# A change to a kernel

A Trainium2 kernel in Tile for eight cores. Each change is traced through the code before it is run; then its result is given, and at the end why.

## The inputs

From the reference program:

~~~python
kernel_name = 'mk_seq_postln_d1_jaxref_r8_4d3ddc'
~~~

The reference program's inputs, by name, type and shape, before any split over the cores:

~~~text
L0_attn_x: bfloat16 [16, 512, 128]
L0_attn_Wq: bfloat16 [128, 128]
L0_attn_Wk: bfloat16 [128, 128]
L0_attn_Wv: bfloat16 [128, 128]
L0_attn_Wo: bfloat16 [128, 128]
L0_attn_bo: bfloat16 [128]
L0_ffn_gamma: bfloat16 [128]
L0_ffn_beta: bfloat16 [128]
L0_ffn_Wg: bfloat16 [8, 128]
L0_ffn_W1: bfloat16 [8, 128, 512]
L0_ffn_b1: bfloat16 [8, 512]
L0_ffn_W2: bfloat16 [8, 512, 128]
L0_ffn_b2: bfloat16 [8, 128]
~~~

## The kernel

This version passes the check below.

~~~python
from contextlib import ExitStack
import ml_dtypes
import numpy as np
import concourse.bass as bass
import concourse.tile as tile
from concourse import mybir
from concourse.libnrt import (
    PhysicalAddress,
    get_dma_mask_from_physical,
    logical_to_physical_core_id,
)
BF = mybir.dt.bfloat16
F32 = mybir.dt.float32
ALU = mybir.AluOpType
ACT = mybir.ActivationFunctionType
AX = mybir.AxisListType
ET = mybir.EngineType
_N_CORES = 8
EPS = 1e-5
NB, S, D = 2, 512, 128
H, HD = 16, 8
E, F = 8, 512
def input_shard_spec():
    return {"L0_attn_x": (("core_a", "core_b", "hbm"), None, None)}
def _const_tables():
    p = np.arange(128)
    ident = np.eye(128, dtype=np.float32)
    maskv = (p[:, None] // 32 == np.arange(32)[None, :] // 8).astype(np.float32)
    tri = (np.arange(32)[None, :] >= p[:, None] % 32).astype(np.float32)
    maskk = np.repeat(((p[:, None] % 32) // 8 == np.arange(4)[None, :]), 32, axis=1).astype(np.float32)
    return np.concatenate([ident, maskk, maskv, tri], axis=1).astype(ml_dtypes.bfloat16)
UNITS = [[0]] + [[i, 16 - i] for i in range(1, 8)] + [[8]]
STEPS = [(kbs, pr) for kbs in UNITS for pr in range(2)]
SCALE = float(1.0 / np.sqrt(8.0))
def kernel(tc: tile.TileContext, ins: dict, outs: list) -> None:
    nc = tc.nc
    cbf_d = nc.inline_tensor(_const_tables(), name="cbf")
    with ExitStack() as ctx:
        _body(tc, nc, ctx, ins, outs[0], cbf_d)
def _body(tc, nc, ctx, ins, out, cbf_d):
    x = ins["L0_attn_x"]
    V, P, A, T = nc.vector, nc.gpsimd, nc.scalar, nc.tensor
    const = ctx.enter_context(tc.sbuf_pool(name="const", bufs=1))
    work = ctx.enter_context(tc.sbuf_pool(name="work", bufs=2))
    ptp = ctx.enter_context(tc.sbuf_pool(name="ptp", bufs=9))
    hp = ctx.enter_context(tc.sbuf_pool(name="hp", bufs=3))
    drp = ctx.enter_context(tc.tile_pool(name="drp", bufs=2, space=bass.MemoryType.DRAM))
    ps_m = ctx.enter_context(tc.psum_pool(name="ps_m", bufs=2))
    actx = ctx.enter_context(ExitStack())
    ps_sc = actx.enter_context(tc.psum_pool(name="ps_sc", bufs=2, reuse_waits="tile"))
    ps_nd = actx.enter_context(tc.psum_pool(name="ps_nd", bufs=1, reuse_waits="tile"))
    ctx.enter_context(tc.manual_schedule())
    x_sb = [const.tile([128, 4, D], BF, name=f"x_sb{b}") for b in range(NB)]
    cbf = const.tile([128, 320], BF, name="cbf_sb")
    wq = const.tile([128, 128], BF, name="wq")
    wk = const.tile([128, 128], BF, name="wk")
    wv = const.tile([128, 128], BF, name="wv")
    wo = const.tile([128, 128], BF, name="wo")
    nc.sync.dma_start(out=x_sb[0][:], in_=x[0].rearrange("(p t) d -> p t d", t=4))
    A.dma_start(out=cbf[:], in_=cbf_d[:])
    nc.sync.dma_start(out=wk[:], in_=ins["L0_attn_Wk"][:])
    A.dma_start(out=wq[:], in_=ins["L0_attn_Wq"][:])
    nc.sync.dma_start(out=wv[:], in_=ins["L0_attn_Wv"][:])
    nc.sync.dma_start(out=x_sb[1][:], in_=x[1].rearrange("(p t) d -> p t d", t=4))
    nc.sync.dma_start(out=wo[:], in_=ins["L0_attn_Wo"][:])
    ident = cbf[:, 0:128]
    maskk = cbf[:, 128:256].rearrange("p (j c) -> p j c", j=4)
    maskv = cbf[:, 256:288]
    tri = cbf[:, 288:320]
    dummy = const.tile([128, 512], BF, name="dummy")
    V.memset(dummy[:], 0.0)
    warm = const.tile([128, 1], F32, name="warm")
    V.memset(warm[:], 0.0)
    A.activation(warm[:], warm[:], ACT.Exp)
    nhalf = const.tile([128, 8], F32, name="nhalf")
    P.memset(nhalf[:], -0.5)
    econst = const.tile([128, 32], F32, name="econst")
    P.memset(econst[:], float(np.e))
    bo_bc = const.tile([128, D], BF, name="bo_bc")
    P.dma_start(out=bo_bc[:], in_=ins["L0_attn_bo"][:].partition_broadcast(128))
    gam = const.tile([128, 1], BF, name="gam")
    bet = const.tile([128, 1], BF, name="bet")
    P.dma_start(out=gam[:], in_=ins["L0_ffn_gamma"][:].rearrange("(d o) -> d o", o=1))
    P.dma_start(out=bet[:], in_=ins["L0_ffn_beta"][:].rearrange("(d o) -> d o", o=1))
    wg = const.tile([8, 128], BF, name="wg")
    P.dma_start(out=wg[:], in_=ins["L0_ffn_Wg"][:])
    b1sb = const.tile([32, 128], BF, name="b1sb")
    P.dma_start(out=b1sb[:], in_=ins["L0_ffn_b1"].rearrange("e (c p) -> (e c) p", p=128))
    b2sb = const.tile([8, 128], BF, name="b2sb")
    P.dma_start(out=b2sb[:], in_=ins["L0_ffn_b2"][:])
    w1 = const.tile([128, E, F], BF, name="w1")
    w2 = const.tile([128, E, 4, D], BF, name="w2")
    for e in range(0, E, 2):
        nc.sync.dma_start(out=w1[:, e:e + 2, :], in_=ins["L0_ffn_W1"][e:e + 2].rearrange("e d f -> d e f"))
        nc.sync.dma_start(out=w2[:, e:e + 2], in_=ins["L0_ffn_W2"][e:e + 2].rearrange("e (c p) d -> p e c d", p=128))
    xb = [const.tile([128, 4, D], F32, name=f"xb{b}") for b in range(NB)]
    qt = [const.tile([128, S], BF, name=f"qt{b}") for b in range(NB)]
    xt = [const.tile([128, S], BF, name=f"xt{b}") for b in range(NB)]
    kbd = [const.tile([128, 16, 4, 32], BF, name=f"kbd{b}") for b in range(NB)]
    vbd = [const.tile([128, 16, 4, 32], BF, name=f"vbd{b}") for b in range(NB)]
    wgt = const.tile([128, 8], BF, name="wgt")
    b1t = const.tile([128, 32], F32, name="b1t")
    gt = [const.tile([128, 4, 8], F32, name=f"gt{b}") for b in range(NB)]
    x2 = [const.tile([128, 4, D], F32, name=f"x2{b}") for b in range(NB)]
    xnt = [const.tile([128, S], BF, name=f"xnt{b}") for b in range(NB)]
    acc = [const.tile([128, 4, D], F32, name=f"acc{b}") for b in range(NB)]
    attnT = [const.tile([128, 16, 32], BF, name=f"attnT{b}") for b in range(NB)]
    mine = [const.tile([128, 4, D], BF, name=f"mine{b}") for b in range(NB)]
    recv = [const.tile([128, _N_CORES, 4, D], BF, name=f"recv{b}") for b in range(NB)]
    def prep_small():
        t = ps_m.tile([128, 512], BF, name="misc")
        T.transpose(t[:, 0:8], wg[:], ident[0:8, 0:8])
        T.transpose(t[:, 8:40], b1sb[:], ident[0:32, 0:32])
        V.tensor_copy(out=wgt[:], in_=t[:, 0:8])
        V.tensor_copy(out=b1t[:], in_=t[:, 8:40])
    def prep_xt(b):
        t = ps_m.tile([128, 4, 128], BF, name="misc")
        for i in range(4):
            T.transpose(t[:, i], x_sb[b][:, i, :], ident)
        V.tensor_copy(out=xt[b][:].rearrange("d (p t) -> d t p", t=4), in_=t[:])
    kt = [const.tile([128, 16, 32], BF, name=f"kt{b}") for b in range(NB)]
    def evac(eng, o, i):
        if eng is A:
            A.copy(out=o, in_=i)
        else:
            eng.tensor_copy(out=o, in_=i)
    def prep_k(b, eng):
        t = ps_m.tile([128, 512], F32, name="misc")
        T.matmul(t[:], wk[:], xt[b][:], start=True, stop=True)
        evac(eng, kt[b][:].rearrange("p k c -> p (k c)"), t[:])
    def prep_kbd(b, k4, eng):
        eng.tensor_tensor(out=kbd[b][:, k4 * 4:k4 * 4 + 4], in0=kt[b][:, k4 * 4:k4 * 4 + 4].unsqueeze(2).to_broadcast([128, 4, 4, 32]),
                          in1=maskk.unsqueeze(1).to_broadcast([128, 4, 4, 32]), op=ALU.mult)
    def prep_q(b, eng):
        t = ps_m.tile([128, 512], F32, name="misc")
        T.matmul(t[:], wq[:], xt[b][:], start=True, stop=True)
        evac(eng, qt[b][:], t[:])
    def prep_v(b, k4):
        t = ps_m.tile([128, 512], F32, name="misc")
        for i in range(4):
            kb = k4 * 4 + i
            for j in range(4):
                T.matmul(t[32 * j:32 * j + 32, i * 128:(i + 1) * 128], xt[b][:, kb * 32:kb * 32 + 32], wv[:],
                         start=True, stop=True, skip_group_check=True)
        V.tensor_tensor(out=vbd[b][:, k4 * 4:k4 * 4 + 4].rearrange("p k g c -> p (k g) c"),
                        in0=t[:].rearrange("p (a c) -> p a c", c=32),
                        in1=maskv.unsqueeze(1).to_broadcast([128, 16, 32]), op=ALU.mult)
    sct, ptt, ndt = {}, {}, {}
    def wid(kbs):
        return sum(512 - 32 * kb for kb in kbs)
    def att_s(b, n, fillw=0):
        kbs, pr = STEPS[n]
        sc = ps_sc.tile([128, 2, 512], F32, name="sc")
        if fillw:
            for gi in range(4):
                T.matmul(sc[32 * gi:32 * gi + 32, 0, 0:fillw], dummy[:, 0:32], dummy[:, 0:fillw], start=True, stop=True, skip_group_check=True)
        c0 = 0
        for kb in kbs:
            w = 512 - 32 * kb
            for gi in range(2):
                g = pr * 2 + gi
                T.matmul(sc[:, gi, c0:c0 + w], kbd[b][32 * g:32 * g + 32, kb].rearrange("p j c -> p (j c)"),
                         qt[b][32 * g:32 * g + 32, 32 * kb:512], start=True, stop=True)
            c0 += w
        pt = ptp.tile([128, 2, 512], BF, name="pt")
        A.activation(pt[:, :, 0:c0], sc[:, :, 0:c0], ACT.Exp, scale=SCALE)
        c0 = 0
        for kb in kbs:
            V.tensor_tensor(out=pt[:, :, c0:c0 + 32], in0=pt[:, :, c0:c0 + 32],
                            in1=tri.unsqueeze(1).to_broadcast([128, 2, 32]), op=ALU.mult)
            c0 += 512 - 32 * kb
        ptt[b, n] = pt
    def att_pv(b, u):
        kbs = UNITS[u]
        pts = [ptt.pop((b, 2 * u + pr)) for pr in range(2)]
        if b not in ndt:
            ndt[b] = [ps_nd.tile([128, S], F32, name=f"nd{i}") for i in range(2)]
        c0 = 0
        for kb in kbs:
            w = 512 - 32 * kb
            for half in range(2):
                for g in range(4):
                    dn = half ^ (g // 2)
                    lhs = maskv if dn else vbd[b][:, kb, g, :]
                    T.matmul(ndt[b][dn][32 * g:32 * g + 32, 32 * kb:512], lhs, pts[g // 2][:, g % 2, c0:c0 + w],
                             start=kb == 0, stop=kb == 8, skip_group_check=True)
            c0 += w
    rect, att_t, scr = {}, {}, {}
    def att_norm(b):
        num, den = ndt[b]
        dt_ = work.tile([128, 16, 4, 8], F32, name="dent")
        rc = work.tile([128, 16, 4], F32, name="rc")
        rec = work.tile([128, S], F32, name="rec")
        at = work.tile([128, 16, 32], BF, name="at")
        scr[b] = drp.tile([128, S], BF, name="scr")
        V.transpose(dt_[:].rearrange("p k j d -> p (k j d)"), den[:])
        yield
        V.reciprocal(rc[:], dt_[:, :, :, 0])
        V.transpose(rec[:].rearrange("p (k j d) -> p k j d", j=4, d=8), rc[:].unsqueeze(3).to_broadcast([128, 16, 4, 8]))
        yield
        V.tensor_tensor(out=at[:].rearrange("p i q -> p q i"), in0=num[:].rearrange("p (q i) -> p q i", i=16),
                        in1=rec[:].rearrange("p (q i) -> p q i", i=16), op=ALU.mult)
        nc.sync.dma_start(out=scr[b][:], in_=at[:].rearrange("p i q -> p (i q)"))
        src = scr[b][:].rearrange("(h d) (q c) -> d q h c", d=8, c=32)
        for i in range(8):
            eng = P if i % 3 == 2 else nc.sync
            eng.dma_start(out=attnT[b][i::8], in_=src[i])
        yield
    mvt = {}
    def ffn_pre(b):
        pj = ps_m.tile([128, 4, D], F32, name="misc")
        av = attnT[b][:].rearrange("p h c -> p (h c)")
        for t in range(4):
            T.matmul(pj[:, t], av[:, t::4], wo[:], start=True, stop=True)
        z = work.tile([128, 4, D], F32, name="z")
        V.tensor_tensor(out=z[:], in0=pj[:], in1=xb[b][:], op=ALU.add)
        yield
        st = work.tile([128, 4, 6], F32, name="st")
        mv = work.tile([128, 4, 2], F32, name="mv")
        for i in range(4):
            V.bn_stats(st[:, i], z[:, i])
        yield
        for i in range(4):
            V.bn_aggr(mv[:, i], st[:, i])
        vv = work.tile([128, 2, 4], F32, name="vv")
        V.tensor_scalar(vv[:, 0], mv[:, :, 1], EPS, None, op0=ALU.add)
        V.tensor_scalar(vv[:, 1], mv[:, :, 1], 1.0 + EPS, EPS * EPS, op0=ALU.mult, op1=ALU.add)
        rr = work.tile([128, 2, 4], F32, name="rr")
        P.tensor_tensor(out=rr[:], in0=vv[:], in1=nhalf[:].rearrange("p (a c) -> p a c", a=2), op=ALU.pow)
        yield
        yield
        yield
        xh = work.tile([128, 4, D], BF, name="xh")
        r1x2 = work.tile([128, 4], F32, name="r1x2")
        for i in range(2):
            V.tensor_scalar(xh[:, i], z[:, i], mv[:, i, 0:1], rr[:, 1, i:i + 1], op0=ALU.subtract, op1=ALU.mult)
        P.tensor_scalar(r1x2[:], rr[:, 0], 2.0, None, op0=ALU.mult)
        yield
        for i in range(2, 4):
            V.tensor_scalar(xh[:, i], z[:, i], mv[:, i, 0:1], rr[:, 1, i:i + 1], op0=ALU.subtract, op1=ALU.mult)
        yield
        t = ps_m.tile([128, 512], BF, name="misc")
        for i in range(4):
            T.transpose(t[:, i * 128:(i + 1) * 128], xh[:, i, :], ident)
        V.tensor_scalar(xnt[b][:], t[:], gam[:], bet[:], op0=ALU.mult, op1=ALU.add)
        yield
        yield
        lg = ps_m.tile([128, 4, 8], F32, name="misc")
        for i in range(4):
            T.matmul(lg[:, i], xnt[b][:, i * 128:(i + 1) * 128], wgt[:], start=True, stop=True)
        lgs = work.tile([128, 4, 8], F32, name="lgs")
        V.tensor_copy(out=lgs[:], in_=lg[:])
        m8 = work.tile([128, 4, 8], F32, name="m8")
        for i in range(4):
            V.max(m8[:, i], lgs[:, i])
        ex = work.tile([128, 4, 8], F32, name="ex")
        V.tensor_tensor(out=ex[:], in0=lgs[:], in1=m8[:, :, 0:1].to_broadcast([128, 4, 8]), op=ALU.subtract)
        P.tensor_tensor(out=ex[:], in0=econst[:].rearrange("p (a c) -> p a c", a=4), in1=ex[:], op=ALU.pow)
        for i in range(4):
            P.tensor_scalar(x2[b][:, i], z[:, i], mv[:, i, 0:1], r1x2[:, i:i + 1], op0=ALU.subtract, op1=ALU.mult)
        msk = work.tile([128, 4, 8], F32, name="msk")
        V.tensor_tensor(out=msk[:], in0=lgs[:], in1=m8[:, :, 1:2].to_broadcast([128, 4, 8]), op=ALU.is_ge)
        yield
        yield
        yield
        yield
        yield
        yield
        zs = work.tile([128, 4], F32, name="zs")
        V.tensor_reduce(zs[:], ex[:], axis=AX.X, op=ALU.add)
        V.tensor_tensor(out=ex[:], in0=ex[:], in1=msk[:], op=ALU.mult)
        ts = work.tile([128, 4], F32, name="ts")
        V.tensor_reduce(ts[:], ex[:], axis=AX.X, op=ALU.add)
        V.scalar_tensor_tensor(ts[:], zs[:], 1e-9, ts[:], op0=ALU.mult, op1=ALU.add)
        V.reciprocal(ts[:], ts[:])
        V.tensor_tensor(out=gt[b][:], in0=ex[:], in1=ts[:].unsqueeze(2).to_broadcast([128, 4, 8]), op=ALU.mult)
        gtb = work.tile([128, 4, 8], BF, name="gtb")
        V.tensor_copy(out=gtb[:], in_=gt[b][:])
        yield
        yield
        t = ps_m.tile([128, 512], BF, name="misc")
        for i in range(4):
            T.transpose(t[0:8, i * 128:(i + 1) * 128], gtb[:, i, :], ident)
        gtt = work.tile([8, S], BF, name="gtt")
        V.tensor_copy(out=gtt[:], in_=t[0:8, :])
        yield
        yield
        t = ps_m.tile([128, 4, D], F32, name="misc")
        for i in range(4):
            T.matmul(t[:, i], gtt[:, i * 128:(i + 1) * 128], b2sb[:], start=True, stop=True)
        V.tensor_tensor(out=acc[b][:], in0=t[:], in1=x2[b][:], op=ALU.add)
        yield
    htt = {}
    def moe_up(b, e, c):
        if c == 0:
            htt[b, e] = hp.tile([128, 4, S], BF, name="ht")
        ht = htt[b, e]
        hps = mpool[0].tile([128, 512], F32, name="hps")
        T.matmul(hps[:], w1[:, e, c * 128:(c + 1) * 128], xnt[b][:], start=True, stop=True)
        A.activation(ht[:, c], hps[:], ACT.Gelu_apprx_tanh, bias=b1t[:, e * 4 + c:e * 4 + c + 1])
    yt = {}
    def moe_down(b, e, i, late=False):
        ht = htt[b, e]
        if i == 0:
            yt[0] = mpool[1].tile([128, 4, D], F32, name="y")
        y = yt[0]
        for c in range(4):
            T.matmul(y[:, i], ht[:, c, i * 128:(i + 1) * 128], w2[:, e, c], start=c == 0, stop=c == 3)
        for k in (range(4) if i == 3 else ()) if not late else (i,):
            V.scalar_tensor_tensor(acc[b][:, k], y[:, k], gt[b][:, k, e:e + 1], acc[b][:, k], op0=ALU.mult, op1=ALU.add)
    def warmup(n, cols):
        for _ in range(n):
            T.matmul(wps[0][:, 0:cols], dummy[:, 0:128], dummy[:, 0:cols], start=True, stop=True, skip_group_check=True)
    def final_ln(b, lo=0, hi=4):
        n = hi - lo
        st = work.tile([128, 4, 6], F32, name="stf")
        mv = work.tile([128, 4, 2], F32, name="mvf")
        for i in range(lo, hi):
            V.bn_stats(st[:, i], acc[b][:, i])
        yield
        for i in range(lo, hi):
            V.bn_aggr(mv[:, i], st[:, i])
        v3 = work.tile([128, 4], F32, name="v3")
        V.tensor_scalar(v3[:, 0:n], mv[:, lo:hi, 1], EPS, None, op0=ALU.add)
        r3 = work.tile([128, 4], F32, name="r3")
        P.tensor_tensor(out=r3[:, 0:n], in0=v3[:, 0:n], in1=nhalf[:, 0:n], op=ALU.pow)
        yield
        yield
        yield
        for i in range(lo, hi):
            V.tensor_scalar(mine[b][:, i], acc[b][:, i], mv[:, i, 0:1], r3[:, i - lo:i - lo + 1], op0=ALU.subtract, op1=ALU.mult)
        yield
    def send(cc, b):
        recv_sem = cc.sems[b]
        for arm in tc.SwitchCoreId(engines=[ET.Pool, ET.SP], n=128):
            rank = arm.logical % 8
            root = logical_to_physical_core_id(arm.logical - rank, arm.node_id_4)
            ra = PhysicalAddress.from_phys(root, node_id=arm.node_id_4)
            if rank != 0:
                mask = get_dma_mask_from_physical(arm.pa.phys, root)
                cc.remote_dma(recv[b][:, rank], mine[b][:], remote_sem=recv_sem, pid=ra.pnc,
                              routing_id=ra.rid, dma_engine_mask=mask)
            else:
                if b == 0:
                    cc.wait_entry_barrier(synchronizes=[recv[0][:], recv[1][:]])
                o = out.rearrange("(r b) (p t) d -> b p r (t d)", b=NB, t=4)[b]
                nc.sync.dma_start(out=o[:, 0], in_=mine[b][:].rearrange("p t d -> p (t d)"))
                total = 0
                for r in range(1, 8):
                    src = logical_to_physical_core_id(arm.logical + r, arm.node_id_4)
                    total += bin(get_dma_mask_from_physical(src, root)).count("1")
                cc.wait_inc(recv_sem, total, acquire=[recv[b][:]])
                nc.sync.dma_start(out=o[:, 1:8], in_=recv[b][:, 1:8].rearrange("p r t d -> p r (t d)"))
    mpool = []
    order = [0, 3, 1, 2]
    def prep1():
        prep_small()
        yield
        prep_xt(1)
        yield
        prep_k(1, V)
        yield
        prep_q(1, V)
        for k4 in order:
            prep_kbd(1, k4, P)
        yield
        for k4 in order:
            prep_v(1, k4)
            yield
    ndt[0] = [ps_nd.tile([128, S], F32, name=f"nd{i}") for i in range(2)]
    wps = [ndt[0][0]]
    warmup(6, 512)
    prep_xt(0)
    warmup(1, 512)
    tk = ps_m.tile([128, 16, 32], F32, name="misc")
    tkf = tk[:].rearrange("p k c -> p (k c)")
    T.matmul(tkf, wk[:], xt[0][:], start=True, stop=True)
    V.tensor_tensor(out=kbd[0][:, 0:4], in0=tk[:, 0:4].unsqueeze(2).to_broadcast([128, 4, 4, 32]),
                    in1=maskk.unsqueeze(1).to_broadcast([128, 4, 4, 32]), op=ALU.mult)
    prep_q(0, A)
    A.copy(out=kt[0][:].rearrange("p k c -> p (k c)"), in_=tkf)
    warmup(2, 512)
    for k4 in order[1:]:
        prep_kbd(0, k4, P)
    for b in range(NB):
        P.tensor_tensor(out=xb[b][:], in0=x_sb[b][:], in1=bo_bc[:].unsqueeze(1).to_broadcast([128, 4, D]), op=ALU.add)
    jobs = []
    def tick():
        if jobs:
            try:
                next(jobs[0])
            except StopIteration:
                jobs.pop(0)
                tick()
    def idle(n):
        for _ in range(n):
            yield
    seq = [(b, n) for b in range(NB) for n in range(18)]
    pv = []
    for b, n in seq:
        att_s(b, n)
        if b == 0 and n < 4:
            prep_v(0, order[n])
        if n % 2 == 1:
            pv.append((b, n // 2))
        if (b, n) == (0, 5):
            jobs.append(prep1())
        if n % 2 == 1 and len(pv) > 1 and not (b, n) == (1, 3):
            att_pv(*pv.pop(0))
        if (b, n) == (1, 5):
            att_pv(*pv.pop(0))
        if (b, n) == (1, 1):
            jobs += [att_norm(0), idle(6), ffn_pre(0)]
        tick()
    while pv:
        att_pv(*pv.pop(0))
    for _ in att_norm(1):
        pass
    actx.close()
    mpool.append(ctx.enter_context(tc.psum_pool(name="ps_h", bufs=4, reuse_waits="tile")))
    mpool.append(ctx.enter_context(tc.psum_pool(name="ps_y", bufs=2, reuse_waits="tile")))
    ups = [(b, e, c) for b in range(NB) for e in range(E) for c in range(4)]
    for _ in range(6):
        moe_up(*ups.pop(0))
        tick()
    while jobs:
        tick()
    jobs += [idle(10), ffn_pre(1)]
    def moe(k):
        b, e, i = k // 32, (k // 4) % 8, k % 4
        if ups:
            moe_up(*ups.pop(0))
        moe_down(b, e, i, late=k >= 60)
        if k == 32:
            jobs.append(final_ln(0))
        tick()
    for k in range(56):
        moe(k)
    with tc.collective(replica_groups=[list(range(8))], shared_outs=[recv[0][:], recv[1][:]], sems=2) as cc:
        send(cc, 0)
        for k in range(56, 64):
            moe(k)
        for _ in final_ln(1):
            pass
        send(cc, 1)
~~~

## The check

Each version is built for the chip and then run in the instruction-level simulator with its race detector on. The run must end, and the outputs must be finite and agree with the reference within bounds. A version can fail by a data race, a semaphore race, a deadlock, NaN or inf, wrong values, a read of memory that it has not written, or a refusal by the build. The simulator fills memory that was never written with NaN and refuses most reads of bytes that still belong to an earlier tile. Tile gives a tile its slot at its first write; tiles of one tag take their slots in the order in which the code first writes them, while other ready work may be reordered; a deadlock over slots is found when the kernel is built.

## Change 1, to the kernel above

~~~diff
--- before.py
+++ after.py
@@ -164,12 +164,15 @@
             c0 += w
         pt = ptp.tile([128, 2, 512], BF, name="pt")
         A.activation(pt[:, :, 0:c0], sc[:, :, 0:c0], ACT.Exp, scale=SCALE)
+        ptt[b, n] = pt
+    def att_tri(b, n):
+        kbs, pr = STEPS[n]
+        pt = ptt[b, n]
         c0 = 0
         for kb in kbs:
             V.tensor_tensor(out=pt[:, :, c0:c0 + 32], in0=pt[:, :, c0:c0 + 32],
                             in1=tri.unsqueeze(1).to_broadcast([128, 2, 32]), op=ALU.mult)
             c0 += 512 - 32 * kb
-        ptt[b, n] = pt
     def att_pv(b, u):
         kbs = UNITS[u]
         pts = [ptt.pop((b, 2 * u + pr)) for pr in range(2)]
@@ -396,24 +399,26 @@
         for _ in range(n):
             yield
     seq = [(b, n) for b in range(NB) for n in range(18)]
-    pv = []
-    for b, n in seq:
-        att_s(b, n)
-        if b == 0 and n < 4:
-            prep_v(0, order[n])
-        if n % 2 == 1:
-            pv.append((b, n // 2))
-        if (b, n) == (0, 5):
+    vat = {0: 0, 1: 3, 4: 1, 6: 2}
+    for idx, (b, n) in enumerate(seq):
+        att_s(b, n, fillw=320 if n % 2 == 0 and idx else 0)
+        if b == 0 and n in vat:
+            prep_v(0, vat[n])
+        if (b, n) == (0, 7):
             jobs.append(prep1())
-        if n % 2 == 1 and len(pv) > 1 and not (b, n) == (1, 3):
-            att_pv(*pv.pop(0))
-        if (b, n) == (1, 5):
-            att_pv(*pv.pop(0))
+        tick()
+        if idx:
+            att_tri(*seq[idx - 1])
+        if n % 2 == 1 and idx > 1:
+            pb, pn = seq[idx - 2]
+            if (b, n) != (1, 3):
+                att_pv(pb, pn // 2)
         if (b, n) == (1, 1):
             jobs += [att_norm(0), idle(6), ffn_pre(0)]
-        tick()
-    while pv:
-        att_pv(*pv.pop(0))
+        if (b, n) == (1, 4):
+            att_pv(1, 0)
+    att_tri(*seq[-1])
+    att_pv(1, 8)
     for _ in att_norm(1):
         pass
     actx.close()
~~~

### Trace

1. The diff, hunk by hunk.
 - `att_s`: `ptt[b, n] = pt` now directly follows the Exp. The triangular multiply moves to a new `att_tri(b, n)`, touching tag `pt` (SBUF, bufs=9) and `tri`.
 - The loop passes `fillw=320` on even steps except the first. This writes `sc` (PSUM, first of its two banks) from `dummy`.
 - `prep_v(0, ...)` follows `vat` (steps 0, 1, 4, 6), touching `vbd[0]` and tag `misc`.
 - `prep1` starts at (0,7) instead of (0,5).
 - `tick()` moves from the end of the iteration to just after `prep_v`, ahead of the `jobs +=` at (1,1).
 - `att_pv` takes its unit from `seq[idx - 2]`. (1,3) is skipped, (1,4) does unit 0 of batch 1, and the tail does `att_tri` and `att_pv(1, 8)`.

2. Filler: can it spoil scores? The operands are `dummy[:, 0:32]` and `dummy[:, 0:320]`, bf16, zeroed by `V.memset(dummy[:], 0.0)`. Output is 32 partitions at 32*gi, 320 fp32, inside one 2 KiB bank. Score matmuls follow with `start=True`, so they overwrite. Unit 0 is 512 wide. Unit i is (512-32i) + 32i = 512. Unit 8 is 256, leaving columns 256 to 319 holding zeros, but the Exp reads only `0:c0` = 256. The scores in `sc[:, 0]` use one row strip, while the filler uses all 128 rows, so its row groups overlap those of the scores and the two are not concurrent row tiles. By the Trainium skill (TensorE), matmuls start and complete in program order. The filler leaves scores intact.

3. Is every mask multiply emitted before its `att_pv`? At odd n, the unit is that of step n-2, with steps n-3 and n-2. Iteration n runs `att_tri(*seq[idx - 1])`, covering n-1; n-2 was covered one iteration earlier.
 - First: (0,3) does unit 0, steps 0 and 1, masked at iterations 1 and 2.
 - Middle: (0,11) does unit 4, steps 8 and 9, masked at 9 and 10.
 - Boundary: (1,1) does (0,8), steps 16 and 17, masked at (0,17) and (1,0).
 - Last: (1,17) does unit 7; then the tail masks step 17 and does unit 8.
 Batch 1 runs 0 at (1,4), 1 at (1,5), through 8. No unit is lost or repeated. At most five `pt` tiles are live, against nine slots.

4. Is `vbd[0]` written in time? Unit u uses kb = u and 16-u. Group 0 is made at step 0, and unit 0 runs at step 3. Group 3 is made at step 1, needed by unit 1 (kb 15) at step 5. Group 1 is made at step 4, needed by unit 4 at step 11. Group 2 is made at step 6, needed by unit 5 (kb 11) at step 13. Each write precedes its read.

5. Does `prep1` finish before batch 1's scores? Started at (0,7) and ticked there: prep_small at 7, xt at 8, k at 9, q and kbd at 10, and the four `prep_v` at 11 to 14. At 15 it raises StopIteration and `jobs` empties. `qt[1]` and `kbd[1]` are emitted before (1,0).

6. `ps_nd` has bufs=1: does batch 1 take the slots before `att_norm(0)` has read them? `att_norm(0)` is appended at (1,1), after that iteration's tick. Its three parts run at (1,2), (1,3) and (1,4). The last reads `num` in the tick at (1,4), and `att_pv(1, 0)` comes later in that same iteration. The reads precede the new first write, so no slot cycle arises.

7. The job chain is now one tick later. Does anything after the loop depend on how far it got? The code after the loop is `for _ in range(6): moe_up(*ups.pop(0)); tick()`, and `moe_up` does `T.matmul(hps[:], w1[:, e, c * 128:(c + 1) * 128], xnt[b][:], ...)` with b = 0. The sole writer of `xnt[0]` is in `ffn_pre(0)`: `V.tensor_scalar(xnt[b][:], t[:], gam[:], bet[:], ...)`. Its resumptions are:
 - 1: `pj` and `z`.
 - 2: `bn_stats`.
 - 3: `bn_aggr`, `vv`, `rr`.
 - 4 and 5: empty.
 - 6: `xh` 0 and 1.
 - 7: `xh` 2 and 3.
 - 8: transposes and the `xnt` write.
 The eighth must occur inside the loop.

8. Counting the version before the change: `att_norm(0)` resumes at (1,1), (1,2), (1,3). At (1,4) it ends and `idle(6)` takes (1,4) to (1,9). At (1,10) idle ends and the same tick starts `ffn_pre(0)`. Iterations (1,10) to (1,17) give eight resumptions, so `xnt[0]` is written in the last one.

9. Counting the changed version: `att_norm(0)` resumes at (1,2), (1,3), (1,4). At (1,5) it ends and idle takes (1,5) to (1,10). `ffn_pre(0)` starts at (1,11), and (1,11) to (1,17) give seven resumptions. The seventh writes `xh` 2 and 3 and yields. The tail calls `att_tri`, `att_pv(1, 8)` and iterates `att_norm(1)` directly, without any `tick()`.

10. Is there another writer of `xnt[0]` before the first `moe_up`? `xnt` comes from `const.tile` with no memset, and no DMA targets it. The first `moe_up(0, 0, 0)` is therefore traced reading `xnt[0]` with no earlier write. Only the `tick()` after that call emits the eighth resumption. Dependencies follow the traced order, so that later write is not a producer for this read; it can only come after it. The read covers all 128 partitions and 512 columns of a tile with no first write, hence no slot contents of its own.

11. Remaining places: `while jobs: tick()` still completes `ffn_pre(0)` before `moe(0)`, so `gt[0]` and `acc[0]` are in order. The collective is untouched. `att_tri` is the same legal VectorE multiply on SBUF as before.

12. Weighing: masks, units, `vbd`, slots and filler all close. The shifted tick leaves `ffn_pre(0)` one resumption short, so the first expert matmul reads `xnt[0]` unwritten on every schedule. Were it to execute, NaN would follow, but the unwritten read itself comes first. The forecast is failure by reading a tile that was never written.

Verdict before the run: it reads memory that it has not written, or goes out of bounds (chance of passing: 3 in 100).

### Result

The version read memory that it had not written, or went out of bounds.

~~~text
concourse.bass_interp.WorkerFailure: Worker process crashed during simulation: 1 (exit code 1), 2 (exit code 1), 3 (exit code 1), 4 (exit code 1), 5 (exit code 1), 6 (exit code 1), 7 (exit code 1), 8 (exit code 1)
Worker 1 raised RuntimeError: Attempt to read data for sbuf tensor xnt0_180 (id: 41) accessed memory that's uninitialized
(The other workers' errors are in this exception's `raised`, and on stderr.)
~~~

## Trying a fix

Steps 9 and 10 found this fault. The message's `xnt0_180` is their `xnt[0]`, still unwritten at the first `moe_up`; workers 1 to 8 all crashed there. A repair must restore one resumption inside the loop; shortening `idle(6)` does so while keeping the new tick position.

~~~diff
--- before.py
+++ after.py
@@ -415,5 +415,5 @@
                 att_pv(pb, pn // 2)
         if (b, n) == (1, 1):
-            jobs += [att_norm(0), idle(6), ffn_pre(0)]
+            jobs += [att_norm(0), idle(5), ffn_pre(0)]
         if (b, n) == (1, 4):
             att_pv(1, 0)
~~~

`att_norm(0)` still resumes at (1,2) to (1,4); `idle(5)` covers (1,5) to (1,9). `ffn_pre(0)` then resumes eight times from (1,10) to (1,17), so `xnt[0]` precedes every `moe_up`. `attnT[0]` is filled at (1,4), earlier than its use. No tile is added. The remaining risk is a second fault in the moved masks or the filler, which the early crash could have hidden; their traced order looks sound. Chance of passing: 93 in 100.

The patched version passed the check.

The run confirms that one `idle` step fewer closes the read under the simulator; the patched version was not run on a chip. It cures the fault, keeps every part of the change, and gives up one empty step between `att_norm(0)` and `ffn_pre(0)`. By the same count, one `tick()` after the loop and before the first `moe_up` would also do, so "must restore one resumption inside the loop" is too strict. "workers 1 to 8 all crashed there" says too much: all eight crashed, but the printed read error is Worker 1's.

## Why change 1 failed

The deciding rule, from the check's text, is that a version can fail by a read of memory that it has not written, as it does here by the first expert matmul's read of `xnt[0]`. Tile takes its dependencies from the order in which the code issues the accesses, so none can make an earlier read wait for a later write.

In the kernel before the change `att_norm(0)` starts at (1,1), and the eighth resumption of `ffn_pre(0)` falls at (1,17), inside the loop.

A chip would be harmed too (not run): the first up-projection, `moe_up(0, 0, 0)`, would multiply whatever SBUF held and give wrong values; the later ones are issued after the write.

The trace in hindsight. The forecast before the run of the change was right, and by the real cause. Steps 7 to 9 decided it, and a recount agrees. Step 10's "no memset, and no DMA targets it" holds against the code.

Step 2's "The scores in `sc[:, 0]` use one row strip" holds as well: with `g = pr * 2 + gi`, one step uses one strip there, and it is strip 0 wherever a filler runs, since fillers run only where `pr` is 0.

The failing run settles the unwritten read. The patched version keeps the filler, mask split and unit order, so its pass also settles those closures under the simulator.

To carry over. When a change moves the call that advances hand-stepped generators relative to the line that queues them, recount the resumptions up to the first consumer, inside the loop or after it, and check that the yield segment holding the write is reached before it.
